# A change to a kernel

A Trainium2 kernel in raw Bass. Each change is traced through the code before it is run; then its result is given, and at the end why.

## The inputs

From the reference program:

~~~python
kernel_name = 'mk_flamingo_gated_d1_seqx_r8_3ce19a'
~~~

The reference program's inputs, by name, type and shape:

~~~text
x: float32 [64, 64, 128]
ctx_1024: float32 [64, 64, 128]
mask_Bx1xS2_if1: int32 [64, 1, 64]
g_xattn: float32 [1]
g_ffn: float32 [1]
L0_xattn_Wq: float32 [128, 128]
L0_xattn_bq: float32 [128]
L0_xattn_Wk: float32 [128, 128]
L0_xattn_bk: float32 [128]
L0_xattn_Wv: float32 [128, 128]
L0_xattn_bv: float32 [128]
L0_xattn_Wo: float32 [128, 128]
L0_xattn_bo: float32 [128]
L0_ffn_W1: float32 [8, 128, 512]
L0_ffn_b1: float32 [8, 512]
L0_ffn_W2: float32 [8, 512, 128]
L0_ffn_b2: float32 [8, 128]
L0_ffn_Wr: float32 [128, 8]
L0_ffn_br: float32 [8]
~~~

## The kernel

This version passes the check below. Parts that the changes do not touch are left out, as marked.

~~~python
import math
from contextlib import ExitStack
import numpy as np
import concourse.bass as bass
from concourse import mybir
F32 = mybir.dt.float32
F16 = mybir.dt.float16
I32 = mybir.dt.int32
ALU = mybir.AluOpType
ACT = mybir.ActivationFunctionType
AX = mybir.AxisListType
PE_ENGINE, SP_ENGINE = mybir.EngineType.PE, mybir.EngineType.SP
P = 128
B, S, D = 64, 64, 128
H, HD = 16, 8
T = B * S // P
NE, FF = 8, 512
FC = FF // P
NS = T + NE - 1
NA = 4
STK = 32
ROW_MASK = 25
MASKED = -60000.0
SCALE = 1.0 / math.sqrt(HD)
EPS = 1e-5
OUT_OF_RANGE = 8192
RING = 4
GOT = 12
W_SCALE = 64.0
QX = D + NE
ROW = 144
R_LOGIT, R_MEAN, R_VAR, R_STD, R_GATE, R_ID = 128, 136, 137, 138, 139, 140
CAP = 33 * P
SORTED = NE * CAP + P
GRP = 4
CHUNKS = ((0, 4), (4, 8), (8, 16), (16, 24), (24, 32))
GROUPS = ((0, 6), (6, 14), (14, 22), (22, 28), (28, 32))
EARLY = 2
SPLIT = GROUPS[EARLY][1]
# ... lines 40 to 42 left out
STEPS = F0 + NS + 3
FRING = 8
C_ID, C_COS, C_SIN, C_IOTA, C_REV, C_POW, C_EPS, NCF = 0, 128, 136, 144, 184, 192, 193, 194
K_ID, K_TRI, K_ONE, K_EXP, K_SEL, K_BASE, NCH = 0, 128, 256, 384, 1408, 2432, 2440
def constants():
# ... lines 48 to 57 left out
    f[:, C_COS:C_COS + HD] = np.tile(c, (P // S, 1))
    f[:, C_SIN:C_SIN + HD] = np.tile(s, (P // S, 1))
# ... lines 60 to 77 left out
def wait(eng, sem, n):
    if n > 0:
        eng.wait_ge(sem, n)
def alone(eng, passed):
    eng.sem_inc(passed, 1)
def build(nc, x, ctx_t, mask, g_x, g_f, Wq, bq, Wk, bk, Wv, bv, Wo, bo, W1, W1r, W2, b2, Wr, br,
          x_t, WoN, const_f, const_h, const_i, rows, out):
    stack = ExitStack()
    with stack:
        def sb(name, shape, dt=F32):
            return stack.enter_context(nc.sbuf_tensor(name, shape, dt))
        def sem(name):
            return stack.enter_context(nc.semaphore(name))
# ... lines 91 to 98 left out
        ones_h = ch[:, K_ONE:K_ONE + P]
# ... lines 100 to 113 left out
        bq_bc = sb("bq_bc", [P, D])
# ... lines 115 to 137 left out
        x_all = sb("x_all", [P, T, ROW])
# ... lines 139 to 144 left out
        rstd = sb("rstd", [P, T, 1])
        qk = sb("qk", [P, 2, 2 * D])
        rot = sb("rot", [P, 2, 2 * D])
        rot_s = sb("rot_s", [P, 2, 2 * D])
        WIN = 2 * H * STK + 8
        stk = sb("stk", [P, 2, WIN], F16)
        kT = sb("kT", [P, 2, NA, P], F16)
# ... lines 152 to 173 left out
        ohsum = sb("ohsum", [P, len(GROUPS) + 1, NE], F16)
        ohpart = sb("ohpart", [P, len(GROUPS), NE])
        place = sb("place", [P, T, NE])
        dest = sb("dest", [P, T])
        dest_i = sb("dest_i", [P, T], I32)
        end_i = sb("end_i", [P, NE], I32)
        end_f = sb("end_f", [P, 2, NE])
# ... lines 181 to 200 left out
        gT = sb("gT", [P, 2, 2, P], F16)
        hT = sb("hT", [P, 2, FC, P])
        fin = sb("fin", [P, FRING, D])
        ps = [stack.enter_context(nc.psum_tensor(f"ps{i}", [P, 1024], F32)) for i in range(4)]
        bank = [ps[i // 2][:, 512 * (i % 2):512 * (i % 2) + 512] for i in range(8)]
        ps_st = ps[0]
        ps_s = ps[1]
        ps_onT = bank[4][:, 0:P]
        ps_op = bank[4][:, P:P + QX]
        ps_rank = [bank[6 if g <= EARLY else 1][:, 136:136 + 8 * NE] for g in range(len(GROUPS))]
        ps_end = [bank[n][:, 208:208 + NE] for n in (6, 1)]
        ps_stk = bank[5].bitcast(F16)
        ps_mx = bank[5].bitcast(F16)[:, 0:P]
        ps_q = bank[6][:, 0:D]
        ps_lx = bank[6][:, D:QX]
        ps_qx = bank[6][:, 0:QX]
        ps_kv = bank[6][:, 2 * D:4 * D]
        ps_o = bank[7][:, 0:2 * P]
        ps_oT = bank[7][:, 2 * P:4 * P]
        s_wq, s_wkv, s_wr, s_const, s_cf, s_mk, s_qb, s_kb, s_vo, s_late, s_bld, s_ids = (sem(n) for n in (
# ... lines 221 to 234 left out
        kbd_ld = [sem(f"kbd_loaded{i}") for i in range(RING)]
# ... lines 236 to 243 left out
        (g_var, g_std, g_step, g_dif, g_exp, g_oh, g_sum, g_rank, g_dest, g_gate, g_end, g_endi, g_off, g_te, g_read) = (
            sem(n) for n in (
                "route_var_eps", "route_rstd", "route_step", "route_differences", "route_exp", "route_onehot",
                "route_counted", "route_ranks", "route_places", "route_gates", "route_ends", "route_ends_copied",
                "tile_offsets", "tile_experts", "route_ranks_read"))
# ... lines 249 to 261 left out
        def chunk_of(t):
            return next(c for c, (a, b) in enumerate(CHUNKS) if a <= t < b)
        def heads(a, first, n):
            return a[:, first:first + n * STK].rearrange("p (h r) -> p h r", r=STK)
        def q_stack(par):
            return heads(stk[:, par, :], 0, H)
        def k_stack(par):
            return heads(stk[:, par, :], H * STK + 8, H)
        def over_h(a, n):
            return a.rearrange("p (o d) -> p o d", o=1).broadcast_to([P, n, HD])
        def pipeline(step):
            for i in range(STEPS):
                step(i)
        def live(t):
            return 0 <= t < T
        def tile(u):
            return 0 <= u < NS
        def t_bank(u):
            return 6 if u < 4 else 6 + u % 2
        def y_bank(u):
            return 5 if u < 4 else (5, 0)[u % 2]
        def used(which, u):
            return max((v + 1 for v in range(u) if which(v) == which(u)), default=0)
        GROUP_AT = {b - 1 + 6: g for g, (a, b) in enumerate(GROUPS)}
        STATS_AT = {i: (4 + 2 * i, 5 + 2 * i) if i < 4 else (i + 8,) for i in range(T - 8)}
        RSTD_AT = {1: 1, 3: 2, 7: 3, 11: 4, 15: 5, 19: 6, 23: 7}
        SCATTER_AT = {**{i: 1 for i in (16, 17, 18, 19, 21, 22, 24, 25, 26, 27, 29, 30, 31)}, 32: 4, 33: 5, 38: 3, 39: 3, 42: 4}
        EXPERT_AT = {4 + 3 * e: e for e in range(NE)}
# ... lines 290 to 314 left out
            def rows_of(c):
                a, b = CHUNKS[c]
                sp.dma_start(x_all[:, a:b, 0:D], x_d[:, a:b, :]).then_inc(s_x[c], 16)
            def columns_of(c):
                a, b = CHUNKS[c]
                sp.dma_start(xt_all[:, a:b, :], xt_d[:, a:b, :]).then_inc(s_xt[c], 16)
            def context_of(c):
                a, b = CHUNKS[c]
                sp.dma_start(ct_all[:, a:b, :], ct_d[:, a:b, :]).then_inc(s_xt[c], 16)
# ... lines 324 to 359 left out
            def row_tile(t, slot, offset):
                wait(sp, f_fin, t - GOT + 1)
                alone(sp, sp_passed)
                if t >= GOT:
                    u = t - GOT
                    sp.wait_ge(f_st[u % FRING], 16 * (u // FRING + 1))
                    alone(sp, sp_passed)
                sp.dma_start(got[:, slot, :], rows[bass.ds(offset, P), :]).then_inc(f_got[slot], 16)
            def row_tiles(a, b):
                for t in range(a, b):
                    if (t - a) % 8 == 0:
                        n = min(8, b - t)
                        offs = nc.values_load_multi_w_load_instructions(
                            off_i[0:1, t:t + n], engines=[SP_ENGINE], min_val=0, max_val=SORTED - P,
                            skip_runtime_bounds_check_because="a tile starts in the region of its expert or on the last blank rows")[1]
                    row_tile(t, t % GOT, offs[(t - a) % 8])
# ... lines 376 to 401 left out
            def rstd_of(c):
                ts = slice(c * GRP, (c + 1) * GRP)
                pool.wait_ge(rv1, c + 1)
                pool.tensor_tensor(rstd[:, ts, :], rvar[:, ts, :],
                                   cf[:, C_POW:C_POW + 1].rearrange("p (o n) -> p o n", o=1).broadcast_to([P, GRP, 1]),
                                   ALU.pow).then_inc(rs1, 1)
            def rstd2_of(g):
                a, b = GROUPS[g]
                pool.wait_ge(g_var, g + 1)
                pool.tensor_tensor(x_all[:, a:b, R_STD:R_STD + 1], rvar2[:, a:b, :],
                                   cf[:, C_POW:C_POW + 1].rearrange("p (o n) -> p o n", o=1).broadcast_to([P, b - a, 1]),
                                   ALU.pow).then_inc(g_std, 1)
            rstd_of(0)
            sent = [0]
            def scatter():
                t = sent[0]
                g = next(n for n, (a, b) in enumerate(GROUPS) if a <= t < b)
                pool.wait_ge(g_dest, g + 1)
                pool.wait_ge(g_gate, g + 1)
                alone(pool, pool_passed)
                pool.indirect_dma_start(
                    out=rows, out_offset=bass.IndirectOffsetOnAxis(ap=dest_i[:, t:t + 1], axis=0),
                    in_=x_all[:, t, :], in_offset=None,
                    bounds_check=SORTED - 1, oob_is_err=False).then_inc(g_sent[t >= SPLIT], 16)
                sent[0] += 1
# ... lines 427 to 475 left out
        def _(act):
# ... lines 477 to 487 left out
            def step(i):
# ... lines 489 to 537 left out
                if live(t):
                    act.wait_ge(onT_done, t + 1)
                    wait(act, op_done, t - 1)
                    act.activation(onT[:, t % 2, :], ps_onT, ACT.Copy).then_inc(onT_ev, 1)
                t = i
                if live(t):
# ... lines 544 to 558 left out
                if tile(u):
                    act.wait_ge(f_h, u + 1)
                    wait(act, f_y, u - 1)
                    act.activation(hT[:, u % 2, :, :].rearrange("p c n -> p (c n)"), bank[2 + u % 2], ACT.Gelu,
                                   scale=1.0 / W_SCALE).then_inc(f_gelu, 1)
            pipeline(step)
        @block.tensor
        def _(pe):
            pe.wait_ge(s_wq, 16)
            pe.wait_ge(s_wr, 16)
            pe.wait_ge(s_avg, 1)
            pe.matmul(bank[0][:, 0:D], avg[:, :], wq_t[:, :], start=True, stop=True)
            pe.matmul(bank[0][:, D:QX], avg[:, :], wr_n[:, :], start=True, stop=True).then_inc(s_means, 1)
            def rank_of(g):
                a, b = GROUPS[g]
                n = b - a
                pe.wait_ge(g_oh, g + 1)
                pe.wait_ge(g_sum, g + 1)
                if g > EARLY:
                    pe.wait_ge(p_rdy, T)
                    pe.wait_ge(g_read, g)
                o = ps_rank[g][:, 0:n * NE].rearrange("p (t e) -> p t e", e=NE)
                pe.matmul(o, tri_h, oh[:, a:b, :], start=True, stop=False)
                for m in range(n - 1):
                    k = n - 1 - m
                    pe.matmul(o[:, m + 1:n, :], ones_h,
                              oh[:, a + m:a + m + 1, :].broadcast_to([P, k, NE]), start=False, stop=False)
                mm = pe.matmul(o, ones_h, ohsum[:, g:g + 1, :].broadcast_to([P, n, NE]), start=False, stop=True)
                if g in (EARLY, len(GROUPS) - 1):
                    mm = pe.matmul(ps_end[g > EARLY], ones_h, ohsum[:, g + 1, :], start=True, stop=True)
                mm.then_inc(g_rank, 1)
            experts = {}
            def expert_numbers(u):
                a, b = (0, N1) if u < N1 else (N1, NS)
                if (u - a) % 8 == 0:
                    pe.wait_ge(g_te, 1 if u < N1 else 2)
                    n = min(8, b - u)
                    regs = nc.values_load_multi_w_load_instructions(
                        te_i[0:1, u:u + n], engines=[PE_ENGINE], min_val=0, max_val=NE - 1,
                        skip_runtime_bounds_check_because="the number of an expert is a sum of seven comparisons, so 0 to 7")[1]
                    experts.update({u + m: r for m, r in enumerate(regs)})
            def rows_transposed(u):
                if u == 0:
                    pe.wait_ge(s_w1lo, NE)
                    pe.wait_ge(s_w2ld, 16 * NE)
                    pe.wait_ge(s_bh, 3)
                    pe.wait_ge(v_ev, 4 * T)
                expert_numbers(u)
                if u == 5:
                    pe.wait_ge(on_done, T)
                pe.wait_ge(f_z, u + 1)
                wait(pe, f_lo, used(t_bank, u))
                pe.transpose(bank[t_bank(u)][:, 0:P], z[:, u % 2, :], ident).then_inc(f_T, 1)
            def first_layer(u):
                e, par = experts[u], u % 2
                if u == 0:
                    pe.wait_ge(mx_done, T)
                pe.wait_ge(f_lo, u + 1)
                wait(pe, f_gelu, u - 1)
                for c in range(FC):
                    o = bank[2 + par][:, P * c:P * c + P]
                    w_h = w1_h[:, bass.ds(e, 1), P * c:P * c + P].rearrange("p o n -> p (o n)")
                    w_l = w1_l[:, bass.ds(e, 1), P * c:P * c + P].rearrange("p o n -> p (o n)")
                    pe.matmul(o, w_h, gT[:, par, 0, :], start=True, stop=False)
                    pe.matmul(o, w_h, gT[:, par, 1, :], start=False, stop=False)
                    mm = pe.matmul(o, w_l, gT[:, par, 0, :], start=False, stop=True)
                mm.then_inc(f_h, 1)
            def second_layer(u):
                e, par = experts.pop(u), u % 2
                if u == 0:
                    pe.wait_ge(mxT_ev, T)
                if u == 5:
                    pe.wait_ge(p_rdy, T)
                pe.wait_ge(f_gelu, u + 1)
                wait(pe, f_fin, used(y_bank, u))
# ... lines 634 to 636 left out
                for c in range(FC):
                    mm = pe.matmul(o, hT[:, par, c, :], w2_f[:, bass.ds(e, 1), c, :].rearrange("p o n -> p (o n)"),
                                   start=False, stop=(c == FC - 1))
                mm.then_inc(f_y, 1)
            def step(i):
                t = i
                if live(t):
                    par = t % 2
                    if t == 0:
                        pe.wait_ge(s_wc, 3)
                        pe.wait_ge(s_ks, 1)
                        pe.wait_ge(s_bq, 2)
                        pe.wait_ge(s_const, 16)
                    c = chunk_of(t)
                    if t == CHUNKS[c][0]:
                        pe.wait_ge(s_xt[c], 32)
                    wait(pe, v_ev, 4 * t)
                    wait(pe, lx_ev, t)
                    if GROUP_AT.get(i - 4, len(GROUPS)) <= EARLY:
                        rank_of(GROUP_AT[i - 4])
                    pe.matmul(ps_qx, xt_all[:, t, :], wqx[:, :], start=True, stop=True)
                    pe.matmul(ps_kv, ct_all[:, t, :], wkv[:, :], start=True, stop=False)
                    pe.matmul(ps_kv[:, 0:D], pick, bk_h[:, :], start=False, stop=True).then_inc(qkv_done, 1)
                t = i - 1
                if live(t):
                    par = t % 2
                    pe.wait_ge(hi_done, 2 * t + 2)
                    pe.wait_ge(lo_done, t + 1)
                    pe.wait_ge(mrow, t + 1)
                    wait(pe, mxT_ev, t - 1)
                    wait(pe, qT_ev, t)
                    for w in range(2):
                        first = w * (H * STK + 8)
                        for a in range(NA):
                            c = (w * NA + a) * P
                            mm = pe.transpose(ps_stk[:, c:c + P], stk[:, par, first + a * P:first + a * P + P], ident_h)
                    mm.then_inc(stk_done, 1)
                t = i - 4
                if live(t):
                    s, par = t % RING, t % 2
                    pe.wait_ge(p_rdy, t + 1)
                    pe.wait_ge(v_ev, t * 4 + 4)
                    wait(pe, on_done, t)
                    for b in range(2):
                        for j in range(8):
                            r = 32 * (j % 4)
                            c = (j // 4) * P + b * S
                            mm = pe.matmul(ps_o[r:r + 32, c:c + S], vx[:, s, b, j, :], pr[:, par, j, b, :],
                                           start=True, stop=True)
                    mm.then_inc(pv_done, 1)
                if GROUP_AT.get(i - 4, -1) > EARLY:
                    rank_of(GROUP_AT[i - 4])
                if tile(i - F0):
                    rows_transposed(i - F0)
                t = i - 5
                if live(t):
                    if t == 0:
                        pe.wait_ge(s_cs, 2)
                    pe.wait_ge(on_done, t + 1)
                    wait(pe, x2_done, t)
                    pe.transpose(ps_onT, on[:, t % 2, :], ident).then_inc(onT_done, 1)
                if tile(i - F0 - 1):
                    first_layer(i - F0 - 1)
                t = i - 2
                if live(t):
                    s = t % RING
                    pe.wait_ge(kbd_ld[s], (t // RING) * 64 + 64)
                    pe.wait_ge(qT_ev, t + 1)
                    wait(pe, mx_done, t)
                    for a in range(NA):
                        for b in range(2):
                            mm = pe.matmul(ps_s[S * b:S * b + S, 2 * P * a:2 * P * a + 2 * P], qT[:, s, a, S * b:S * b + S],
                                           kbd[:, s, :, 2 * a + b, :, :].rearrange("p w h k -> p w (h k)"),
                                           start=True, stop=True)
                    mm.then_inc(s_done, 1)
                if i == 3:
                    pe.wait_ge(s_vo, 64)
                    pe.matmul(bank[4][:, 0:NE], wo_n[:, :], id_wr[:, P:QX], start=True, stop=True).then_inc(s_wox, 1)
                t = i - 3
                if live(t):
# ... lines 717 to 719 left out
                    pe.wait_ge(mxT_ev, t + 1)
                    wait(pe, p_rdy, t)
                    for j in range(8):
                        pe.matmul(ps_st[:, P * j:P * j + P], sel_h[:, j, :], mxT[:, par, :], start=True, stop=False)
                        for b in range(2):
                            c = P * j + S * b
                            mm = pe.matmul(ps_st[:, c:c + S],
                                           kbd[:, s, j % 2, 2 * (j // 2) + b, :, :].rearrange("p h k -> p (h k)"),
                                           qT[:, s, j // 2, S * b:S * b + S], start=False, stop=(b == 1))
                    mm.then_inc(st_done, 1)
                t = i - 4
                if live(t):
                    pe.wait_ge(o_ev, t + 1)
                    for n in range(2):
                        mm = pe.transpose(ps_oT[:, P * n:P * n + P], oT[:, t % 2, n, :], ident)
                    mm.then_inc(oT_done, 1)
                t = i - 5
                if live(t):
                    pe.wait_ge(onT_ev, t + 1)
                    pe.matmul(ps_op, pick, c_h[:, :], start=True, stop=False)
                    pe.matmul(ps_op, onT[:, t % 2, :], wo_x[:, :], start=False, stop=True).then_inc(op_done, 1)
                if tile(i - F0 - 2):
                    second_layer(i - F0 - 2)
                t = i - 2
                if live(t):
                    pe.wait_ge(mx_done, t + 1)
# ... lines 746 to 748 left out
                if i == 4:
                    pe.wait_ge(s_prep, 5)
                    pe.wait_ge(s_wow, 2)
                    pe.wait_ge(s_idw, 1)
                    pe.matmul(bank[4][:, P:P + QX], c_bc[:, :], id_wr[:, :], start=True, stop=True).then_inc(s_c, 1)
            pipeline(step)
        @block.vector
        def _(dve):
# ... lines 757 to 765 left out
            def stats_of(t):
                if t == CHUNKS[chunk_of(t)][0]:
                    dve.wait_ge(s_x[chunk_of(t)], 16)
                dve.bn_stats(st6[:, t % 2, :], x_all[:, t, 0:D]).then_inc(bn_s, 1)
                dve.wait_ge(bn_s, t + 1)
                dve.bn_aggr(mv[:, t, :], st6[:, t % 2, :]).then_inc(bn_a, 1)
                if t % GRP == GRP - 1:
                    dve.wait_ge(bn_a, t + 1)
                    ts = slice(t + 1 - GRP, t + 1)
                    dve.tensor_scalar(rvar[:, ts, :], mv[:, ts, 1:2], EPS, None, ALU.add).then_inc(rv1, 1)
# ... lines 776 to 780 left out
            dve.wait_ge(s_means, 1)
            dve.tensor_tensor(wqx[:, 0:D], wq_t[:, :], bank[0][:, 0:D], ALU.subtract).then_inc(s_wc, 1)
            dve.tensor_tensor(wqx[:, D:QX], wr_n[:, :], bank[0][:, D:QX], ALU.subtract).then_inc(s_wc, 1)
            dve.tensor_tensor(id_wr[:, P:QX], wr_n[:, :], bank[0][:, D:QX], ALU.subtract).then_inc(s_wc, 1)
# ... lines 785 to 814 left out
            def output_bias_halves():
                dve.wait_ge(s_c, 1)
                dve.wait_ge(s_cz, 1)
                dve.tensor_copy(c_h[up, :], bank[4][up, P:P + QX]).then_inc(s_cs, 1)
                dve.wait_ge(s_cs, 1)
                dve.tensor_tensor(c_h[low, :], bank[4][low, P:P + QX], c_h[low, :], ALU.subtract).then_inc(s_cs, 1)
            def expert_biases():
                dve.wait_ge(s_bld, 32)
                dve.tensor_copy(b2_h[:, :], b2_f[:, :]).then_inc(s_bh, 1)
                dve.wait_ge(s_bh, 1)
                lo = slice(32, 32 + NE)
                dve.tensor_tensor(b2_h[lo, :], b2_f[lo, :], b2_h[lo, :], ALU.subtract).then_inc(s_bh, 1)
                dve.memset(z[:, :, D - 1:D], 1.0).then_inc(s_bh, 1)
            steps = [0]
            def then(ins):
                steps[0] += 1
                ins.then_inc(g_step, 1)
                dve.wait_ge(g_step, steps[0])
            def over_e(a, n):
                return a.rearrange("p (t o) -> p t o", o=1).broadcast_to([P, n, NE])
            def over_t(a, n):
                return a.rearrange("p (o e) -> p o e", o=1).broadcast_to([P, n, NE])
            def group(g):
                a, b = GROUPS[g]
                return slice(a, b), b - a
            def route_var(g):
                ts, n = group(g)
                dve.wait_ge(bn2_a, GROUPS[g][1])
                dve.tensor_scalar(rvar2[:, ts, :], x_all[:, ts, R_VAR:R_VAR + 1], EPS, None, ALU.add).then_inc(g_var, 1)
            def route_scaled(g):
                ts, n = group(g)
                dve.wait_ge(g_std, g + 1)
                dve.tensor_tensor(logit[:, ts, :], x_all[:, ts, R_LOGIT:R_LOGIT + NE],
                                  x_all[:, ts, R_STD:R_STD + 1].broadcast_to([P, n, NE]), ALU.mult).then_inc(r_logit, 1)
            def route_logits(g):
                ts, n = group(g)
                if g == 0:
                    dve.wait_ge(s_late, 48)
                    dve.wait_ge(s_cf, 16)
                dve.wait_ge(r_logit, 3 * g + 1)
                dve.tensor_tensor(logit[:, ts, :], logit[:, ts, :], over_t(br_bc[:, :], n), ALU.add).then_inc(r_logit, 1)
            def route_max(g):
                ts, n = group(g)
                dve.wait_ge(r_logit, 3 * g + 2)
                dve.tensor_reduce(lmax[:, ts], logit[:, ts, :], AX.X, ALU.max).then_inc(r_logit, 1)
            def route_dif(g):
                ts, n = group(g)
                dve.wait_ge(r_logit, 3 * g + 3)
                dve.tensor_tensor(ldif[:, ts, :], logit[:, ts, :], over_e(lmax[:, ts], n), ALU.subtract).then_inc(g_dif, 1)
            def route_cand(g):
                ts, n = group(g)
                dve.wait_ge(g_dif, g + 1)
                dve.scalar_tensor_tensor(out=cand[:, ts, :], in0=ldif[:, ts, :], scalar=0.0,
                                         in1=over_t(cf[:, C_REV:C_REV + NE], n), op0=ALU.is_ge, op1=ALU.mult
                                         ).then_inc(r_first, 1)
            def route_first(g):
                ts, n = group(g)
                dve.wait_ge(r_first, 3 * g + 1)
                dve.tensor_reduce(cmax[:, ts], cand[:, ts, :], AX.X, ALU.max).then_inc(r_first, 1)
            def route_onehot(g):
                ts, n = group(g)
                dve.wait_ge(r_first, 3 * g + 2)
                dve.tensor_tensor(oh[:, ts, :], cand[:, ts, :], over_e(cmax[:, ts], n), ALU.is_equal).then_inc(g_oh, 1)
            def route_part(g):
                ts, n = group(g)
                dve.wait_ge(g_oh, g + 1)
                dve.tensor_reduce(ohpart[:, g, :], oh[:, ts, :].rearrange("p t e -> p e t"), AX.X, ALU.add
                                  ).then_inc(r_first, 1)
            def route_count(g):
                dve.wait_ge(r_first, 3 * g + 3)
                wait(dve, g_sum, g)
                dve.tensor_tensor(ohsum[:, g + 1, :], ohsum[:, g, :], ohpart[:, g, :], ALU.add).then_inc(g_sum, 1)
            def route_place(g):
                ts, n = group(g)
                dve.wait_ge(g_rank, g + 1)
                if g in (EARLY, len(GROUPS) - 1):
                    k = int(g > EARLY)
                    dve.tensor_copy(end_f[:, k, :], ps_end[k]).then_inc(g_end, 1)
                    if k == 1:
                        dve.tensor_copy(end_i[:, :], ps_end[k]).then_inc(g_endi, 1)
                dve.tensor_tensor(place[:, ts, :], ps_rank[g][:, 0:n * NE].rearrange("p (t e) -> p t e", e=NE),
                                  oh[:, ts, :], ALU.mult).then_inc(g_read, 1)
            def route_dest(g):
                ts, n = group(g)
                dve.wait_ge(g_read, g + 1)
                dve.tensor_reduce(dest[:, ts], place[:, ts, :], AX.X, ALU.add).then_inc(r_dest, 1)
            def route_index(g):
                ts, n = group(g)
                dve.wait_ge(r_dest, 3 * g + 2)
                dve.tensor_copy(dest_i[:, ts], dest[:, ts]).then_inc(g_dest, 1)
            def route_sum(g):
                ts, n = group(g)
                dve.wait_ge(g_exp, g + 1)
                dve.tensor_reduce(lsum[:, ts], lexp[:, ts, :], AX.X, ALU.add).then_inc(r_dest, 1)
            def route_recip(g):
                ts, n = group(g)
                dve.wait_ge(r_dest, 3 * g + 1)
                dve.reciprocal(gate[:, ts], lsum[:, ts]).then_inc(r_dest, 1)
            def route_gates(g):
                ts, n = group(g)
                dve.wait_ge(r_dest, 3 * g + 3)
                dve.tensor_scalar(x_all[:, ts, R_GATE], gate[:, ts], tg[:, 1:2], None, ALU.mult).then_inc(g_gate, 1)
            def prefix_sums(k):
                for n in range(3):
                    d = 1 << n
                    p, q = base[:, k, n % 2, :], base[:, k, 1 - n % 2, :]
                    then(dve.tensor_tensor(q[:, 4:4 + NE], p[:, 4:4 + NE], p[:, 4 - d:4 - d + NE], ALU.add))
            def tile_counts(k):
                dve.wait_ge(g_end, k + 1)
                then(dve.scalar_tensor_tensor(out=n_f[:, :], in0=base_h, scalar=-float(P), in1=end_f[:, k, :],
                                              op0=ALU.mult, op1=ALU.add))
                then(dve.tensor_scalar(n_i[:, k, 0, :], n_f[:, :], float(k * (P - 1)), None, ALU.add))
                then(dve.tensor_scalar(n_i[:, k, 1, :], n_i[:, k, 0, :], 7, None, ALU.arith_shift_right))
                then(dve.tensor_copy(full[:, k, :], n_i[:, k, 1, :]))
                if k == 0:
                    dve.tensor_copy(base[:, k, 0, 5:4 + NE], full[:, k, 0:NE - 1])
                    then(dve.tensor_scalar(jump[:, k, :], full[:, k, 0:NE - 1], -float(P), float(CAP), ALU.mult, ALU.add))
                else:
                    dve.tensor_tensor(base[:, k, 0, 5:4 + NE], full[:, k, 0:NE - 1], done[:, 0:NE - 1], ALU.subtract)
                    then(dve.scalar_tensor_tensor(out=jump[:, k, :], in0=full[:, k, 0:NE - 1], scalar=-float(P),
                                                  in1=room[:, :], op0=ALU.mult, op1=ALU.add))
                prefix_sums(k)
            def og(a, n):
                return a.rearrange("p (o n) -> p o n", o=1).broadcast_to([1, n, NE - 1])
            def tile_tables(k):
# ... lines 940 to 947 left out
                if k == 0:
                    dve.scalar_tensor_tensor(out=off_i[:, ts], in0=cf[0:1, C_IOTA:C_IOTA + n], scalar=float(P),
                                             in1=off_f[:, 0, ts], op0=ALU.mult, op1=ALU.add).then_inc(g_off, 1)
                else:
                    then(dve.tensor_tensor(off_f[:, 1, ts], first[:, ts], off_f[:, 0, ts], ALU.add))
                    dve.tensor_scalar(off_i[:, ts], off_f[:, 1, ts], end_f[0:1, k, NE - 1:NE], None, ALU.min).then_inc(g_off, 1)
                then(dve.tensor_reduce(te_f[:, ts], te_c[:, ts, :], AX.X, ALU.add))
                dve.tensor_copy(te_i[:, ts], te_f[:, ts]).then_inc(g_te, 1)
            def tiles_begun():
                then(dve.tensor_scalar(started[:, 0:NE], base[:, 0, 1, 4:4 + NE], float(N1), None, ALU.min))
                then(dve.tensor_tensor(done[:, :], started[:, 1:NE + 1], started[:, 0:NE], ALU.subtract))
                dve.tensor_scalar(room[:, :], done[:, 1:NE], float(P), float(CAP), ALU.mult, ALU.add)
                then(dve.tensor_scalar(first[:, N1:NS], cf[0:1, C_IOTA:C_IOTA + N2], done[0:1, 0:1], float(P), ALU.add, ALU.mult))
            def step(i):
                before, after, third = (GROUP_AT.get(i - n) for n in (2, 3, 4))
                u = i - F0
                if tile(u):
# ... lines 965 to 967 left out
                    dve.tensor_scalar(z[:, u % 2, 0:D - 1], got[:, s, 0:D - 1], got[:, s, R_MEAN:R_MEAN + 1],
                                      got[:, s, R_STD:R_STD + 1], ALU.subtract, ALU.mult).then_inc(f_z, 1)
                u = i - F0 - 1
                if tile(u):
# ... lines 972 to 976 left out
                if live(t):
                    dve.wait_ge(oT_done, t + 1)
                    wait(dve, on_done, t - 1)
                    o_ps = ps_oT.rearrange("p (h c) -> p h c", c=16)
                    dve.reciprocal(rden[:, t % 2, :], o_ps[:, :, HD]).then_inc(rden_done, 1)
                    dve.wait_ge(rden_done, t + 1)
                    wait(dve, onT_done, t - 1)
                    dve.tensor_tensor(on[:, t % 2, :].rearrange("p (h d) -> p h d", d=HD), o_ps[:, :, 0:HD],
                                      rden[:, t % 2, :].rearrange("p (h o) -> p h o", o=1).broadcast_to([P, H, HD]),
                                      ALU.mult).then_inc(on_done, 1)
                if after is not None:
                    route_dif(after)
                if third is not None:
                    route_sum(third)
                if i - 2 in EXPERT_AT:
                    e = EXPERT_AT[i - 2]
                    dve.wait_ge(s_w1ld[e % 2], 32 * (e // 2 + 1))
                    dve.tensor_tensor(w1_f[:, e % 2, :], w1_f[:, e % 2, :], w1_r[:, e % 2, :], ALU.subtract).then_inc(s_w1c, 1)
                if i - 3 in EXPERT_AT:
                    e = EXPERT_AT[i - 3]
                    dve.wait_ge(s_w1hi, e + 1)
                    dve.scalar_tensor_tensor(out=w1_l[:, e, :], in0=w1_f[:, e % 2, :], scalar=W_SCALE,
                                             in1=w1_h[:, e, :], op0=ALU.mult, op1=ALU.subtract).then_inc(s_w1lo, 1)
                if third is not None:
                    wait(dve, qkv_done, i + 1 if live(i) else 0)
                    route_place(third)
                t = i
                if live(t):
                    if t == 0:
                        dve.wait_ge(s_qb, 16)
                    dve.wait_ge(rs1, t // GRP + 1)
                    dve.wait_ge(qkv_done, t + 1)
                    wait(dve, rope2, t - 1)
                    dve.scalar_tensor_tensor(out=qk[:, t % 2, 0:D], in0=ps_q, scalar=rstd[:, t, :], in1=bq_bc[:, :],
                                             op0=ALU.mult, op1=ALU.add).then_inc(qe_ev, 1)
                t = i - 6
                if live(t):
                    dve.wait_ge(op_done, t + 1)
                    dve.wait_ge(lx_ev, t + 1)
                    dve.tensor_tensor(x_all[:, t, 0:QX], ps_op, x_all[:, t, 0:QX], ALU.add).then_inc(x2_done, 1)
                if after is not None:
                    route_cand(after)
                if third is not None:
                    route_dest(third)
                t = i - 1
                if live(t):
                    dve.wait_ge(stk_done, t + 1)
                    if t >= 2:
                        dve.wait_ge(kbd_ld[(t - 2) % RING], ((t - 2) // RING + 1) * 64)
                    dve.tensor_copy(kT[:, t % 2, :, :].rearrange("p a n -> p (a n)"), ps_stk[:, NA * P:2 * NA * P]
                                    ).then_inc(kT_ev, 1)
                if before is not None:
                    route_scaled(before)
                if after is not None:
                    route_first(after)
                for t in STATS_AT.get(i, ()):
                    stats_of(t)
                if before is not None:
                    route_logits(before)
                if after is not None:
                    route_onehot(after)
                if third is not None:
                    route_index(third)
                t = i - 2
                if live(t):
                    dve.wait_ge(s_done, t + 1)
                    wait(dve, mxT_done, t - 1)
                    dve.tensor_reduce(mx[:, t % 2, 0:H], ps_s[:, :].rearrange("p (h k) -> p h k", k=S), AX.X, ALU.max
                                      ).then_inc(mx_done, 1)
                if before is not None:
                    route_max(before)
                if after is not None:
                    route_part(after)
                if third is not None:
                    route_recip(third)
                t = i
                if live(t):
                    par = t % 2
                    dve.wait_ge(rope_done, t + 1)
                    wait(dve, stk_done, t - 1)
                    win = heads(stk[:, par, :], 0, 2 * H)
                    f = rot[:, par, :].rearrange("p (h d) -> p h d", d=HD)
                    q_f, k_f = (f[:, w * H:w * H + H, :].rearrange("p h (o d) -> p h o d", o=1).broadcast_to([P, H, 2, HD])
                                for w in range(2))
# ... lines 1061 to 1064 left out
                if live(t):
                    dve.wait_ge(x2_done, t + 1)
                    dve.bn_stats(st6b[:, t % 2, :], x_all[:, t, 0:D]).then_inc(bn2_s, 1)
                    dve.wait_ge(bn2_s, t + 1)
# ... lines 1069 to 1077 left out
                if i == 8:
                    dve.wait_ge(s_ids, 16)
                    dve.wait_ge(s_idc, 1)
                    dve.tensor_copy(x_int[:, :, R_ID], ids[:, :]).then_inc(s_idc, 1)
                    dve.wait_ge(s_const2, 16)
                    dve.tensor_copy(ohsum[:, 0, :], base_h).then_inc(s_oh0, 1)
                    dve.memset(base[:, :, :, :], 0.0).then_inc(s_oh0, 1)
                    dve.memset(started[:, :], float(N1)).then_inc(s_oh0, 1)
                if i in GROUP_AT:
                    route_var(GROUP_AT[i])
                if after is not None:
                    route_count(after)
                if third is not None:
                    route_gates(third)
                if i == F0 - 4:
                    tile_counts(0)
                if i == F0 - 3:
                    tile_tables(0)
                if i == F0 - 2:
                    tiles_begun()
                last = max(GROUP_AT) + 4
                if i == last:
                    tile_counts(1)
# ... lines 1101 to 1103 left out
                if tile(u):
# ... lines 1105 to 1107 left out
                    dve.scalar_tensor_tensor(out=fin[:, s, :], in0=bank[y_bank(u)][:, 0:D],
                                             scalar=got[:, u % GOT, R_GATE:R_GATE + 1], in1=got[:, u % GOT, 0:D],
                                             op0=ALU.mult, op1=ALU.add).then_inc(f_fin, 1)
            pipeline(step)
_INS = ['x', 'ctx_1024', 'mask_Bx1xS2_if1', 'g_xattn', 'g_ffn', 'L0_xattn_Wq', 'L0_xattn_bq', 'L0_xattn_Wk',
        'L0_xattn_bk', 'L0_xattn_Wv', 'L0_xattn_bv', 'L0_xattn_Wo', 'L0_xattn_bo', 'W1_rows', 'W1_last_row',
        'L0_ffn_W2', 'L0_ffn_b2', 'L0_ffn_Wr', 'L0_ffn_br']
def kernel(**inputs):
# ... lines 1116 to 1129 left out
    for name in _INS + ["x_t", "WoN"] + list(tables):
        a = np.ascontiguousarray(laid[name] if name in laid else inputs[name])
        arrays[f"in_{name}"] = a
        args.append(nc.dram_tensor(f"in_{name}", a.shape, mybir.dt.from_np(a.dtype), kind="ExternalInput").ap())
    rows = nc.dram_tensor("rows", (SORTED, ROW), F32, kind="Internal").ap()
    out = nc.dram_tensor("out_0", (B, S, D), F32, kind="ExternalOutput").ap()
# ... lines 1136 to 1139 left out
~~~

## The check

Each version is built for the chip and then run in the instruction-level simulator with its race detector on. The run must end, and the outputs must be finite and agree with the reference within bounds. A version can fail by a data race, a semaphore race, a deadlock, NaN or inf, wrong values, a read of memory that it has not written, or a refusal by the build. The simulator fills memory that was never written with NaN and refuses most reads of bytes that still belong to an earlier tile.

## Change 1, to the kernel above

~~~diff
--- before.py
+++ after.py
@@ -207,8 +207,8 @@
         ps_s = ps[1]
         ps_onT = bank[4][:, 0:P]
         ps_op = bank[4][:, P:P + QX]
-        ps_rank = [bank[6 if g <= EARLY else 1][:, 136:136 + 8 * NE] for g in range(len(GROUPS))]
-        ps_end = [bank[n][:, 208:208 + NE] for n in (6, 1)]
+        ps_rank = bank[4][:, 272:272 + 8 * NE]
+        ps_end = bank[4][:, 344:344 + NE]
         ps_stk = bank[5].bitcast(F16)
         ps_mx = bank[5].bitcast(F16)[:, 0:P]
         ps_q = bank[6][:, 0:D]
@@ -574,10 +574,8 @@
                 n = b - a
                 pe.wait_ge(g_oh, g + 1)
                 pe.wait_ge(g_sum, g + 1)
-                if g > EARLY:
-                    pe.wait_ge(p_rdy, T)
-                    pe.wait_ge(g_read, g)
-                o = ps_rank[g][:, 0:n * NE].rearrange("p (t e) -> p t e", e=NE)
+                wait(pe, g_read, g)
+                o = ps_rank[:, 0:n * NE].rearrange("p (t e) -> p t e", e=NE)
                 pe.matmul(o, tri_h, oh[:, a:b, :], start=True, stop=False)
                 for m in range(n - 1):
                     k = n - 1 - m
@@ -585,7 +583,7 @@
                               oh[:, a + m:a + m + 1, :].broadcast_to([P, k, NE]), start=False, stop=False)
                 mm = pe.matmul(o, ones_h, ohsum[:, g:g + 1, :].broadcast_to([P, n, NE]), start=False, stop=True)
                 if g in (EARLY, len(GROUPS) - 1):
-                    mm = pe.matmul(ps_end[g > EARLY], ones_h, ohsum[:, g + 1, :], start=True, stop=True)
+                    mm = pe.matmul(ps_end, ones_h, ohsum[:, g + 1, :], start=True, stop=True)
                 mm.then_inc(g_rank, 1)
             experts = {}
             def expert_numbers(u):
@@ -652,8 +650,6 @@
                         pe.wait_ge(s_xt[c], 32)
                     wait(pe, v_ev, 4 * t)
                     wait(pe, lx_ev, t)
-                    if GROUP_AT.get(i - 4, len(GROUPS)) <= EARLY:
-                        rank_of(GROUP_AT[i - 4])
                     pe.matmul(ps_qx, xt_all[:, t, :], wqx[:, :], start=True, stop=True)
                     pe.matmul(ps_kv, ct_all[:, t, :], wkv[:, :], start=True, stop=False)
                     pe.matmul(ps_kv[:, 0:D], pick, bk_h[:, :], start=False, stop=True).then_inc(qkv_done, 1)
@@ -684,8 +680,6 @@
                             mm = pe.matmul(ps_o[r:r + 32, c:c + S], vx[:, s, b, j, :], pr[:, par, j, b, :],
                                            start=True, stop=True)
                     mm.then_inc(pv_done, 1)
-                if GROUP_AT.get(i - 4, -1) > EARLY:
-                    rank_of(GROUP_AT[i - 4])
                 if tile(i - F0):
                     rows_transposed(i - F0)
                 t = i - 5
@@ -694,6 +688,8 @@
                         pe.wait_ge(s_cs, 2)
                     pe.wait_ge(on_done, t + 1)
                     wait(pe, x2_done, t)
+                    if i - 4 in GROUP_AT:
+                        pe.wait_ge(g_read, GROUP_AT[i - 4] + 1)
                     pe.transpose(ps_onT, on[:, t % 2, :], ident).then_inc(onT_done, 1)
                 if tile(i - F0 - 1):
                     first_layer(i - F0 - 1)
@@ -733,6 +729,10 @@
                     for n in range(2):
                         mm = pe.transpose(ps_oT[:, P * n:P * n + P], oT[:, t % 2, n, :], ident)
                     mm.then_inc(oT_done, 1)
+                if i - 3 in GROUP_AT:
+                    if not live(i - 5):
+                        pe.wait_ge(x2_done, T)
+                    rank_of(GROUP_AT[i - 3])
                 t = i - 5
                 if live(t):
                     pe.wait_ge(onT_ev, t + 1)
@@ -889,10 +889,10 @@
                 dve.wait_ge(g_rank, g + 1)
                 if g in (EARLY, len(GROUPS) - 1):
                     k = int(g > EARLY)
-                    dve.tensor_copy(end_f[:, k, :], ps_end[k]).then_inc(g_end, 1)
+                    dve.tensor_copy(end_f[:, k, :], ps_end).then_inc(g_end, 1)
                     if k == 1:
-                        dve.tensor_copy(end_i[:, :], ps_end[k]).then_inc(g_endi, 1)
-                dve.tensor_tensor(place[:, ts, :], ps_rank[g][:, 0:n * NE].rearrange("p (t e) -> p t e", e=NE),
+                        dve.tensor_copy(end_i[:, :], ps_end).then_inc(g_endi, 1)
+                dve.tensor_tensor(place[:, ts, :], ps_rank[:, 0:n * NE].rearrange("p (t e) -> p t e", e=NE),
                                   oh[:, ts, :], ALU.mult).then_inc(g_read, 1)
             def route_dest(g):
                 ts, n = group(g)
@@ -984,10 +984,45 @@
                     dve.tensor_tensor(on[:, t % 2, :].rearrange("p (h d) -> p h d", d=HD), o_ps[:, :, 0:HD],
                                       rden[:, t % 2, :].rearrange("p (h o) -> p h o", o=1).broadcast_to([P, H, HD]),
                                       ALU.mult).then_inc(on_done, 1)
+                t = i
+                if live(t):
+                    if t == 0:
+                        dve.wait_ge(s_qb, 16)
+                    dve.wait_ge(rs1, t // GRP + 1)
+                    dve.wait_ge(qkv_done, t + 1)
+                    wait(dve, rope2, t - 1)
+                    dve.scalar_tensor_tensor(out=qk[:, t % 2, 0:D], in0=ps_q, scalar=rstd[:, t, :], in1=bq_bc[:, :],
+                                             op0=ALU.mult, op1=ALU.add).then_inc(qe_ev, 1)
+                t = i - 6
+                if live(t):
+                    dve.wait_ge(op_done, t + 1)
+                    dve.wait_ge(lx_ev, t + 1)
+                    dve.tensor_tensor(x_all[:, t, 0:QX], ps_op, x_all[:, t, 0:QX], ALU.add).then_inc(x2_done, 1)
+                if third is not None:
+                    route_place(third)
+                t = i - 1
+                if live(t):
+                    dve.wait_ge(stk_done, t + 1)
+                    if t >= 2:
+                        dve.wait_ge(kbd_ld[(t - 2) % RING], ((t - 2) // RING + 1) * 64)
+                    dve.tensor_copy(kT[:, t % 2, :, :].rearrange("p a n -> p (a n)"), ps_stk[:, NA * P:2 * NA * P]
+                                    ).then_inc(kT_ev, 1)
+                if before is not None:
+                    route_scaled(before)
                 if after is not None:
-                    route_dif(after)
+                    route_cand(after)
                 if third is not None:
                     route_sum(third)
+                    route_dest(third)
+                for t in STATS_AT.get(i, ()):
+                    stats_of(t)
+                if before is not None:
+                    route_logits(before)
+                if after is not None:
+                    route_first(after)
+                if third is not None:
+                    route_recip(third)
+                    route_index(third)
                 if i - 2 in EXPERT_AT:
                     e = EXPERT_AT[i - 2]
                     dve.wait_ge(s_w1ld[e % 2], 32 * (e // 2 + 1))
@@ -997,58 +1032,23 @@
                     dve.wait_ge(s_w1hi, e + 1)
                     dve.scalar_tensor_tensor(out=w1_l[:, e, :], in0=w1_f[:, e % 2, :], scalar=W_SCALE,
                                              in1=w1_h[:, e, :], op0=ALU.mult, op1=ALU.subtract).then_inc(s_w1lo, 1)
-                if third is not None:
-                    wait(dve, qkv_done, i + 1 if live(i) else 0)
-                    route_place(third)
-                t = i
-                if live(t):
-                    if t == 0:
-                        dve.wait_ge(s_qb, 16)
-                    dve.wait_ge(rs1, t // GRP + 1)
-                    dve.wait_ge(qkv_done, t + 1)
-                    wait(dve, rope2, t - 1)
-                    dve.scalar_tensor_tensor(out=qk[:, t % 2, 0:D], in0=ps_q, scalar=rstd[:, t, :], in1=bq_bc[:, :],
-                                             op0=ALU.mult, op1=ALU.add).then_inc(qe_ev, 1)
-                t = i - 6
-                if live(t):
-                    dve.wait_ge(op_done, t + 1)
-                    dve.wait_ge(lx_ev, t + 1)
-                    dve.tensor_tensor(x_all[:, t, 0:QX], ps_op, x_all[:, t, 0:QX], ALU.add).then_inc(x2_done, 1)
-                if after is not None:
-                    route_cand(after)
-                if third is not None:
-                    route_dest(third)
-                t = i - 1
-                if live(t):
-                    dve.wait_ge(stk_done, t + 1)
-                    if t >= 2:
-                        dve.wait_ge(kbd_ld[(t - 2) % RING], ((t - 2) // RING + 1) * 64)
-                    dve.tensor_copy(kT[:, t % 2, :, :].rearrange("p a n -> p (a n)"), ps_stk[:, NA * P:2 * NA * P]
-                                    ).then_inc(kT_ev, 1)
                 if before is not None:
-                    route_scaled(before)
-                if after is not None:
-                    route_first(after)
-                for t in STATS_AT.get(i, ()):
-                    stats_of(t)
-                if before is not None:
-                    route_logits(before)
+                    route_max(before)
                 if after is not None:
                     route_onehot(after)
                 if third is not None:
-                    route_index(third)
+                    route_gates(third)
+                if before is not None:
+                    route_dif(before)
+                if after is not None:
+                    route_part(after)
+                    route_count(after)
                 t = i - 2
                 if live(t):
                     dve.wait_ge(s_done, t + 1)
                     wait(dve, mxT_done, t - 1)
                     dve.tensor_reduce(mx[:, t % 2, 0:H], ps_s[:, :].rearrange("p (h k) -> p h k", k=S), AX.X, ALU.max
                                       ).then_inc(mx_done, 1)
-                if before is not None:
-                    route_max(before)
-                if after is not None:
-                    route_part(after)
-                if third is not None:
-                    route_recip(third)
                 t = i
                 if live(t):
                     par = t % 2
@@ -1085,10 +1085,6 @@
                     dve.memset(started[:, :], float(N1)).then_inc(s_oh0, 1)
                 if i in GROUP_AT:
                     route_var(GROUP_AT[i])
-                if after is not None:
-                    route_count(after)
-                if third is not None:
-                    route_gates(third)
                 if i == F0 - 4:
                     tile_counts(0)
                 if i == F0 - 3:
~~~

### Trace

**Step 1. Inventory, in diff order.**
- Buffers: `ps_rank` becomes one view, bank 4 columns 272 to 335; `ps_end` becomes bank 4 columns 344 to 351. Banks 6 and 1 lose both.
- `rank_of`: the `p_rdy, T` wait goes, `wait(pe, g_read, g)` now covers every group, and `o` is no longer indexed by group.
- `rank_of`: the `ps_end` matmul target changes.
- PE step: the early call before `ps_qx` goes.
- PE step: the late call after `pv_done` goes.
- PE step: `pe.wait_ge(g_read, GROUP_AT[i - 4] + 1)` is added before the `ps_onT` transpose.
- PE step: `rank_of(GROUP_AT[i - 3])` is added after `oT_done` and before the `onT_ev` wait; if `i - 5` is not live, `x2_done, T` is waited first.
- `route_place`: reads the new views.
- DVE step: the `qk`, `x2` and `kT` work moves up. Route work is reordered, `route_dif` moves to the `before` step, the `qkv_done` wait before `route_place` goes, and the expert weight work moves down.
- DVE tail: `route_count` and `route_gates` leave the end of the step.

**Step 2. Do the columns fit and stay apart?** `ps_onT` is 0 to 127, `ps_op` is 128 to 263, ranks take at most 8 × 8 = 64 columns from 272, and ends take 8 from 344. All are below 512 and disjoint. The setup matmuls into bank 4 happen at i = 3 and 4, long before the first rank at i = 14. No bytes overlap.

**Step 3. Does `start=True` in a shared bank damage an open sum?** The Trainium skill's PSUM page says that such a matmul clears the written-bits of the whole bank in the quadrants it touches, but not the data. `rank_of` runs its whole group before `pe.matmul(ps_op, pick, c_h[:, :], start=True, stop=False)`, whose own group then runs without a rank inside it. The end matmul comes after the rank group's `stop=True`. No accumulation is split.

**Step 4. Which steps run which group?** `GROUP_AT` has keys 11, 19, 27, 33, 37. PE ranks at i = 14, 22, 30, 36, 40. DVE `before` falls on 13, 21, 29, 35, 39, `after` one later and `third` one later again: 15, 23, 31, 37, 41. No step holds two roles, so the per-group counters do not interleave.

**Step 5. Do the counters still mean the same instructions?** `r_logit` goes scaled, logits, max, and `route_dif` waits for 3g+3. `r_first` goes cand, first, part. `r_dest` is now sum, dest, recip; `route_index` waits for 3g+2 after recip was issued. All three increments come from VectorE, whose queue the skill calls strict FIFO, so the second increment is dest's. `route_gates` waits for 3g+3. These hold.

**Step 6. Can PE and DVE wait on each other at i = 14?** PE stops in `rank_of(0)` for `g_oh` 1 and `g_sum` 1. DVE step 14 must reach `route_count(0)`. On the way it needs `qkv_done` 15 and `stk_done` 14, both issued earlier in PE step 14, and `op_done` 9 for tile 8, issued in PE step 13. `g_dif` 1 came from DVE step 13. `route_count` now stands before the `s_done` wait, which PE step 14 has issued anyway. The printed waits have no cycle.

At i = 15 PE waits for `g_read` 1 before the `ps_onT` transpose. DVE step 15 reaches `route_place(0)` after `qkv_done` 16, issued at the start of PE step 15, and `op_done` 10 from PE step 14. At i = 40, `x2_done` 32 comes from DVE step 37. This closes too.

**Step 7. Does DVE read bank 4 while PE writes it?** In step 14, `wait(pe, x2_done, t)` with t = 9 means tile 8's `ps_op` was read before the `ps_onT` transpose. DVE's read of the ranks in step 15 comes after `op_done` 10 and `g_rank` 1, and PE's next bank 4 write waits for `g_read` 1. At i = 36, t = 31 is live and `x2_done` 31 is waited. At i = 37 PE writes nothing in bank 4. At i = 40, `g_read` 4 and `x2_done` 32 are waited. PE against DVE is ordered.

**Step 8. Does ACT read bank 4 while PE writes ranks?** In step 14 PE issues `pe.transpose(ps_onT, on[:, t % 2, :], ident).then_inc(onT_done, 1)` for t = 9. ACT then waits for `onT_done` 10 and runs `act.activation(onT[:, t % 2, :], ps_onT, ACT.Copy).then_inc(onT_ev, 1)`, a read of bank 4 over all 128 partitions. PE next reaches `rank_of(0)`, a write of bank 4 over all 128 partitions. Its waits are `g_oh`, `g_sum` and, for g = 0, nothing from `wait(pe, g_read, 0)`. The wait for that read, `pe.wait_ge(onT_ev, t + 1)`, stands after the call.

Is the read ordered through another semaphore? `g_sum` 1 comes from DVE step 14, whose printed waits before `route_count` concern tile 8's `lx_ev`, PE results and DVE's own work; none names `onT_ev` 10. Between transpose and ranks, PE also waits for `mxT_ev` 12 and `o_ev` 11. Their producing lines are left out. If ACT makes them before its `onT` copy of tile 9, they order nothing; only the opposite program order would close the gap. The printed ACT text puts just the `t = i` block and the Gelu after the copy, so `o_ev` for an older tile probably stands before it.

The PSUM page says that a TensorE write and a ScalarE access to one bank and quadrant collide even at disjoint columns. Groups 1, 2 and 3 at i = 22, 30, 36 meet the same window with tiles 17, 25, 31. Group 4 at i = 40 has `x2_done` 32, which implies `onT_ev` 32.

**Step 9. Remaining places.** The expert work keeps its waits on `s_w1ld` and `s_w1hi`. Bank 1 no longer holds ranks, so dropping `p_rdy, T` from `rank_of` frees nothing that it writes. `route_sum` still waits for `g_exp`, and `ldif` has its own columns for each group. The new operands are FP32 PSUM outputs of TensorE and PSUM reads by VectorE with one PSUM input each, which is legal.

**Step 10. Weighing.** Byte ranges, sums, counters and the PE/DVE handshakes close. What stays open is ACT's read of `ps_onT` against the rank matmuls in the same bank, with the only direct wait placed one block too late. The first meeting would be at i = 14. The forecast is a PSUM bank conflict, with some chance that hidden ACT order makes `o_ev` or `mxT_ev` cover it.

Verdict before the run: it fails with a data race (chance of passing: 33 in 100).

### Result

The version failed with a data race.

~~~text
PsumBankConflict: PSUM bank conflict (core 0): PE WRITE(ps2) and the earlier Activation READ(ps2) both use PSUM bank 4, partitions 0-31, and nothing orders them: the earlier instruction is Activation instruction #171 and engine PE is only synchronized with Activation instructions through #170.
Prior Instruction I-1962 : ACT Activation wait:S[attn_projected]>=8 out=[dt.float32@onT_set+128:[[256, 128], [1, 128]]] in=[dt.float32@ps2_set:[[1024, 128], [1, 128]], 0, 1, 0] func=ActivationFunctionType.Copy  update:S[on_copied]++1
Current Instruction I-3784 :  PE Matmult wait:S[route_counted]>=1 out=[dt.float32@ps2_set+272:[[1024, 128], [1, 48]]] in=[dt.float16@oh_set:[[256, 128], [1, 48]], dt.float16@ch_set+128:[[2440, 128], [1, 128]]] start_tensor_calc=True stop_tensor_calc=False tile_size=(128, 128) tile_position=(0, 0) 
~~~

## Trying a fix

Step 8 names this window. The message's `attn_projected` wait of 8 makes the Activation read tile 9's `ps_onT` copy, and the PE write at `ps2` column 272 is group 0's first rank matmul. Before the `rank_of` call, PE must wait for that tile's `onT_ev`; groups 1 to 3 share the line.

~~~diff
--- before.py
+++ after.py
@@ -731,5 +731,7 @@
                     mm.then_inc(oT_done, 1)
                 if i - 3 in GROUP_AT:
-                    if not live(i - 5):
+                    if live(i - 5):
+                        pe.wait_ge(onT_ev, i - 4)
+                    else:
                         pe.wait_ge(x2_done, T)
                     rank_of(GROUP_AT[i - 3])
~~~

At i = 14, 22, 30 and 36 PE now waits for `onT_ev` 10, 18, 26 and 32 before the ranks, so the ScalarE read is finished. PE awaits the same counts right after `rank_of` already, and the copy depends only on the earlier transpose and older projections, so no printed cycle appears. The risk left is a second fault that the first hid, in the reordered route work or in left-out lines. Chance of passing: 85 in 100.

The patched version passed the check.

The run confirms that the patch cures the fault; the patched version was not run on a chip. It gives up the overlap of ACT's copy with the rank matmuls in groups 0 to 3. For groups 0 to 3, calling `rank_of` between `pe.wait_ge(onT_ev, t + 1)` and the first `ps_op` matmul would give the same order by the printed lines; that was not run. Group 4 at i = 40 has no live tile there, so its call would have to stay outside that block. "The copy depends only on the earlier transpose and older projections" is too strong: ACT's queue also holds left-out lines before it.

## Why change 1 failed

Disjoint columns do not help: the Trainium skill's PSUM page keeps engines apart by bank and quadrant. Before the change the ranks lay in banks 6 and 1, away from the copy in bank 4. A chip would be exposed as well: the page says an overlapping TensorE write and ScalarE read raise `PSUM_COLLISION`, and the read can return wrong data.

The trace in hindsight. The forecast was right. Step 8 decided it, with the pair, tile 9 and i = 14 as reported.

One false statement, in step 8: the waits before `route_count` "concern tile 8's `lx_ev`, PE results and DVE's own work". DVE step 14 also waits for `rs1` 4, which Pool increments, for `rope2` 13, whose producer is left out, and for `kbd_ld[3]`. None names the copy, so the finding stands.

The same step's list of PE waits is short: `kbd_ld[0]` 256, `mx_done` 12, `qT_ev` 13 and `p_rdy` 11 also lie between transpose and ranks. VectorE produces `mx_done`. The producers of the other three, and of `mxT_ev` and `o_ev`, are left out, and the step guessed that `o_ev` precedes the copy. The result settles that doubt: no wait before the ranks covered the copy. The patched version passed with the one missing wait added, which bears out the handshakes of steps 6 and 7 in that run.

To carry over. When a PSUM result moves into another bank, list every read and write that any engine makes in that bank, in the quadrants that the moved result's accesses touch, whatever the columns. Check that each of them is ordered with the moved write and with the reads of its result, wherever different engines make the two accesses, by a direct wait or through other semaphores. A wait that stands after a write in the writer's queue does not order an earlier read before that write.
